# A change to a kernel

A Trainium2 kernel in raw Bass. Each change is traced through the code before it is run; then its result is given, and at the end why.

## The inputs

The reference program's inputs, by name, type and shape:

~~~text
L0_attn_hidden_states: float32 [1, 4096, 256]
L0_attn_position_embeddings: float32 [25, 256]
L0_attn_Wq: float32 [256, 256]
L0_attn_Wk: float32 [256, 256]
L0_attn_Wv: float32 [256, 256]
L0_attn_Wpost: float32 [256, 256]
L0_attn_Wrel: float32 [256, 256]
L0_attn_per_dim_scale: float32 [32]
L0_ffn_norm_weight: float32 [256]
L0_ffn_router_weight: float32 [8, 256]
L0_ffn_gate_up_weight: float32 [8, 1408, 256]
L0_ffn_down_weight: float32 [8, 256, 704]
L0_ffn_residual_alpha: float32 []
~~~

## The kernel

This version passes the check below. Parts that the changes do not touch are left out, as marked.

~~~python
from contextlib import ExitStack
import numpy as np
import concourse.bass as bass
from concourse import mybir
ALU = mybir.AluOpType
ACT = mybir.ActivationFunctionType
F32 = mybir.dt.float32
F32R = mybir.dt.float32r
I32 = mybir.dt.int32
AX_X = mybir.AxisListType.X
P = 128
T, D = 4096, 256
KD = D // P
H, DH = 8, 32
HM = 5
HC = P // DH
CHUNK, PAST = 12, 12
CTX = CHUNK + PAST
NPOS = CTX + 1
SOFTCAP = 50.0
Q_SCALE = DH ** -0.5 / np.log(2.0)
K_SCALE = np.log(1.0 + np.e) / np.log(2.0)
LN_EPS, RMS_EPS = 1e-5, 1e-6
GB = 9
GQ = GB * CHUNK
GK = GQ + PAST
NWIN = 3
NG = -(-(-(-T // CHUNK)) // GB)
LASTT = T - (NG - 1) * GQ
NODD, NEVEN = GB // 2, GB - GB // 2
HK = GK // 2
ORDER = list(range(-1, GB, 2)) + list(range(0, GB, 2))
HV = DH + 1
E, HID = 8, 704
TT = T // P
NB = (2 * T + E * (P - 1)) // P
NB_MIN = 2 * T // P
HALF = HID // 2
HCH = -(-HID // P)
HIDP = HCH * P
GU_COLS = KD * 2 * HID
WC = GU_COLS + HCH * D
# ... lines 43 to 50 left out
NXW = 7
# ... lines 52 to 55 left out
OOB = 2 * T
ALPHA_LO, ALPHA_HI = -0.5, 2.0
C_ID, C_TRI, C_ONE, C_IOTA = 0, P, 2 * P, 3 * P
C_MASK = 4 * P
C_TOK = C_MASK + GQ
C_OOB = C_TOK + TT
C_BLK = C_OOB + 1
# ... lines 63 to 69 stand in the diff
    c[:, C_ID:C_ID + P] = np.eye(P)
    c[:, C_TRI:C_TRI + P] = p[:, None] < p[None, :]
    c[:, C_ONE:C_ONE + P] = 1.0
    c[:, C_IOTA:C_IOTA + P] = p[None, :]
    blk = np.repeat(ORDER, CHUNK)
    before = blk[PAST:][None, :] - blk[:, None]
    c[:GK, C_MASK:C_MASK + GQ] = (before >= 0) & (before <= 1)
    c[:, C_TOK:C_TOK + TT] = P * np.arange(TT)[None, :] + p[:, None] + 1
    c[:, C_OOB] = OOB + 1 + p
    c[:, C_BLK:C_BLK + NB] = P * np.arange(NB)[None, :]
    c[:, C_EXP:C_EXP + E] = np.arange(E)[None, :]
# ... lines 81 to 86 stand in the diff
    with ExitStack() as ctx:
        cursor = [-(-nc.sbuf_base // 32) * 32]
        def sb(name, shape, dt=F32, at=None):
            n = 4 * int(np.prod(shape[1:]))
            if at is None:
                at = cursor[0]
                cursor[0] += -(-n // 32) * 32
            return nc.alloc_sbuf_tensor_at(name, shape, dt, offset=at)
        def sem(name):
            return ctx.enter_context(nc.semaphore(name))
        psum = ctx.enter_context(nc.psum_tensor("psum", [P, 8, 512], F32))
        const = sb("const", [P, NC])
        att_w = sb("att_w", [P, 2, KD, D])
        WQ, WK = range(2)
        vp_w = sb("vp_w", [P, 2, 2, KD, D], F32R)
        WV, WP = range(2)
        rel_bd = sb("rel_bd", [P, KD, HC, NPOS])
# ... lines 104 to 108 left out
        blk_load = sb("blk_load", [1, NB], I32)
        first_blk = sb("first_blk", [1, E], I32)
        in_use = sb("in_use", [1, 2], I32)
        xg = sb("xg", [P, NXG, D])
        ident = const[:, C_ID:C_ID + P]
        tri = const[:, C_TRI:C_TRI + P]
# ... lines 115 to 120 stand in the diff
        w_ring = sb("w_ring", [P, NRING, 2, WC], F32R)
        raw_at = cursor[0]
        raw = sb("raw", [P, NST, PC])
        vp_raw = sb("vp_raw", [P, 2, KD, D], at=raw_at)
        xn_all = sb("xn_all", [P, TT, D], at=ring_at)
        x_all = sb("x_all", [P, TT, D], at=ring_at + 2 * 2 * WC * 4)
        spare = sb("spare", [P, 15, D])
# ... lines 128 to 134 stand in the diff
        for name, n in sizes.items():
            at[name] = arena[:, off:off + n]
            off += n
        win = at["win"].rearrange("p (b d) -> p b d", b=NWIN + 1)
        xw = at["xw"].rearrange("p (b d) -> p b d", b=NXW)
        xnT = at["xnT"].rearrange("p (b k n) -> p b k n", b=2, k=KD)
        qT = at["qT"].rearrange("p (b k n) -> p b k n", b=4, k=KD)
# ... lines 142 to 148 stand in the diff
        res = at["res"].rearrange("p (b d) -> p b d", b=2)
        xv = sb("xv", [P, 2, KD, GK], F32R)
        oT_hi = sb("oT_hi", [P, KD, GK], F32R)
        oT_lo = sb("oT_lo", [P, KD, GK], F32R)
        xT = sb("xT", [P, 2, 2, KD, P], F32R, at=arena_at)
        hT = sb("hT", [P, 2, 2, HCH, P], F32R, at=arena_at + 4 * 4 * KD * P)
        assert 4 * KD * P + 4 * HCH * P <= sum(list(sizes.values())[:list(sizes).index("rep")])
# ... lines 156 to 158 left out
        mv = sb("mv", [P, TT, 2])
        st6 = spare[:, 13, 0:TT * 6].rearrange("p (t n) -> p t n", n=6)
        small = sb("small", [P, 8, TT])
        e8 = sb("e8", [P, 8, E])
        e8i = sb("e8i", [P, 3, E], I32)
        sl_i = sb("sl_i", [P, 4, TT], I32)
# ... lines 165 to 167 left out
        rden = sb("rden", [P, H])
# ... lines 169 to 171 left out
        s_tok = sb("s_tok", [P, TT])
# ... lines 173 to 185 left out
        s_xvl = sem("s_xvl")
        s_oth = sem("s_oth")
        s_x = [sem(f"s_x{i}") for i in range(5)]
# ... lines 189 to 212 left out
        s_ini = sem("s_ini")
        s_win = [sem(f"s_win{i}") for i in range(NWIN + 1)]
        s_xr = [sem(f"s_xr{i}") for i in range(NXW)]
        s_xs = sem("s_xs")
        s_nb = sem("s_nb")
# ... lines 218 to 221 left out
        s_te = sem("s_te")
# ... lines 223 to 225 left out
        s_qe = sem("s_qe")
        s_ke = sem("s_ke")
# ... lines 228 to 231 left out
        s_band = [sem(f"s_band{i}") for i in range(2)]
        s_s = sem("s_s")
        s_th = sem("s_th")
        s_ex = sem("s_ex")
        s_mk = sem("s_mk")
        s_mkd = sem("s_mkd")
# ... lines 238 to 243 stand in the diff
        s_po = sem("s_po")
        s_r2 = sem("s_r2")
        s_out = [sem(f"s_out{i}") for i in range(2)]
        s_g = [sem(f"s_g{i}") for i in range(NXG)]
        s_xt = sem("s_xt")
        s_xte = sem("s_xte")
# ... lines 250 to 253 left out
        s_h = sem("s_h")
        s_ht = sem("s_ht")
        s_hta = sem("s_hta")
        s_htb = sem("s_htb")
        s_htl = sem("s_htl")
        s_dn = sem("s_dn")
# ... lines 260 to 267 stand in the diff
        XCH = TT // 4
        X0 = XCH // 2
        PARTS = [(0, X0), (X0, XCH)] + [(i * XCH, (i + 1) * XCH) for i in range(1, TT // XCH)]
        NRT = 4
        def window(g):
            return g % NWIN if g < NG - 1 else NWIN
        def tokens(g):
            return min((g + 1) * GQ, T) - g * GQ
        def stores(g, b):
            return sum(i % 2 == b for i in range(g + 1))
        def piece(n):
            return E - 1 - n // NPC, slice(n % NPC * PC, (n % NPC + 1) * PC)
        def split_slot(e):
            return e if e < NRING else e % 2
# ... lines 282 to 299 stand in the diff
        def x_bank(b):
            return {0: 4, 1: 5}.get(b, 7)
        def tile_rows(dram, i):
            first, last = PARTS[i]
            return dram[first * P:last * P, :].rearrange("(t p) d -> p t d", p=P)
        def near_rows(g):
            t0 = g * GQ - PAST if g else 0
            end, rows = g * GQ + GQ, []
            while t0 < end:
                n = min(end, (t0 // P + 1) * P) - t0
                rows.append((t0 // P, t0 % P, t0 - (g * GQ - PAST), n))
# ... lines 311 to 322 left out
        def _(sp):
            def load_part(i):
                first, last = PARTS[i]
                sp.dma_start(x_all[:, first:last, :], tile_rows(x, i)).then_inc(s_x[i], 16)
            load_part(0)
            for i in range(HC):
                sp.dma_start(q_scale[DH * i:DH * (i + 1), 1:2], dim_scale).then_inc(s_dim, 16)
            sp.dma_start(const[:, :], const_d).then_inc(s_const, 16)
            load_part(1)
            for i, w in enumerate((wq, wk)):
# ... lines 333 to 350 stand in the diff
                        sp.wait_ge(done[i], 16)
            def load_window(g):
                b = window(g)
                if b < NWIN:
                    sp.wait_ge(s_t, g - NWIN + 1)
                    sp.wait_ge(s_xs, g - NWIN + 1)
                rows_stored(s_xnst, g)
                sp.dma_start(win[0:PAST + tokens(g), b, :],
                             xn_d[g * GQ - PAST:g * GQ + tokens(g), :]).then_inc(s_win[b], 16)
            def load_x(g):
                if g >= NXW:
                    sp.wait_ge(s_r2, g - NXW + 1)
                sp.dma_start(xw[PAST:PAST + tokens(g), g % NXW, :], x[g * GQ:g * GQ + tokens(g), :]).then_inc(
                    s_xr[g % NXW], 16)
            def flat_out(g):
                sp.wait_ge(s_bde, g + 1)
                sp.dma_start(bd_d[g], bd[0:GQ, g % 2, :, :].rearrange("q n h -> q (n h)")).then_inc(s_bdw[g % 2], 16)
            def shift_in(g):
                b = g % 2
                sp.wait_ge(s_bdw[b], 16 * (g // 2 + 1))
                if g >= 2:
                    sp.wait_ge(s_rep, g - 1)
                src = bd_d[g].rearrange("(n c) f -> n (c f)", c=CHUNK)[:, 0:CHUNK * CTX * H].rearrange(
                    "n (c f) -> n c f", c=CHUNK)
                r, half = NODD * CHUNK, PAST * H
                dst = shifted[:, b, :, :, :].rearrange("q a n h -> q (a n h)")
                sp.dma_start(dst[0:r, 0:half], src[0:NODD, :, half:2 * half]).then_inc(s_band[b], 16)
                sp.dma_start(dst[0:r, half:2 * half], src[0:NODD, :, 0:half]).then_inc(s_band[b], 16)
                sp.dma_start(dst[r:GQ, :], src[NODD:GB]).then_inc(s_band[b], 16)
            def load_expert(e, i):
                sp.wait_ge(s_w, 1 + 16 * ((e - NRING) * LPE + i))
                half, cols = i // NPC, slice(i % NPC * PC, (i % NPC + 1) * PC)
                sp.dma_start(w_ring[:, e % NRING, half, cols].bitcast(F32), w_split[e, :, half, cols]).then_inc(s_w, 16)
            load_x(0)
            load_x(1)
            for s in range(NG + NSTEP):
# ... lines 387 to 392 left out
                if 5 <= s:
                    g = s - 5
                    sp.wait_ge(s_r2, g + 1)
                    sp.dma_start(out[g * GQ:g * GQ + tokens(g), :], res[PAST:PAST + tokens(g), g % 2, :]).then_inc(
# ... lines 397 to 399 left out
            sp.wait_ge(s_tab, 7)
            for i in range(PCS):
                sp.wait_ge(s_wst[i], 16 * split_stores(NSPL + i))
            for e in range(NRING, E):
                done = sp.value_load(first_blk[0:1, e - 2:e - 1], min_val=1, max_val=NB)
                sp.wait_ge(s_dn, done)
                for i in range(LPE):
                    load_expert(e, i)
            sp.wait_ge(s_w, 1 + 16 * (E - NRING) * LPE)
            for i in range(2):
                sp.wait_ge(s_out[i], 16 * stores(NG - 1, i))
        @block.gpsimd
        def _(pool):
            def normed(t):
                normalised(pool, t)
                pool.tensor_scalar(x_all[:, t, :], xn_all[:, t, :], s_tok[:, t:t + 1], None, ALU.mult).then_inc(s_nrm, 1)
            def add_x(g):
                pool.wait_ge(s_xr[g % NXW], 16 * (g // NXW + 1))
                pool.wait_ge(s_win[window(g)], 16 * windows(g))
                pool.tensor_tensor(xw[0:GK, g % NXW, :], xw[0:GK, g % NXW, :], win[0:GK, window(g), :],
# ... lines 420 to 431 left out
                    pool.wait_ge(s_xt, b - NXG + 1)
                pool.indirect_dma_start(
                    out=xg[:, b % NXG, :], out_offset=None, in_=nrm_d,
                    in_offset=bass.IndirectOffsetOnAxis(ap=gat_i[:, b:b + 1], axis=0),
                    bounds_check=T - 1, oob_is_err=False).then_inc(s_g[b % NXG], 16)
            pool.memset(win[:, 0, :], 0.0).then_inc(s_ini, 1)
# ... lines 438 to 443 stand in the diff
                               ALU.subtract).then_inc(s_vpl, 1)
            for s in range(NG + 3):
                if s == NG - 1:
                    pool.wait_ge(s_tab, 7)
                    pool.wait_ge(s_nrmst, 16 * (TT // NRT))
                    pool.wait_ge(s_rel, 1)
# ... lines 450 to 453 left out
                if 0 <= s - 3 < NG:
                    g = s - 3
                    pool.wait_ge(s_ex, g + 1)
                    pool.tensor_tensor(ex[0:GK, g % 2, 0:HM, :], ex[0:GK, g % 2, 0:HM, :],
                                       mask.rearrange("p (a n) -> p a n", a=1).to_broadcast([GK, HM, GQ]),
                                       ALU.mult).then_inc(s_mk, 1)
                if s == S_N:
                    pool.wait_ge(s_stok, 1)
                for t in range(NPS * (s - S_N), min(NPS * (s - S_N + 1), TT)) if s >= S_N else ():
# ... lines 463 to 479 left out
                stage(pool, blocks, b, scatter)
            total = pool.value_load(in_use[0:1, 1:2], min_val=16 * NB_MIN, max_val=16 * NB)
            pool.wait_ge(s_sc, total)
        @block.scalar
        def _(act):
            act.wait_ge(s_qs, 1)
# ... lines 486 to 499 stand in the diff
                                   scale=small[:, 2, t:t + 1]).then_inc(s_xn, 1)
            def store_xn(i):
                first, last = PARTS[i]
                normalised(act, min(last, XND) - 1)
                normalised(act, last - 1)
                act.dma_start(tile_rows(xn_d, i), xn_all[:, first:last, :]).then_inc(s_xnst[i], 16)
            def store_normed(i):
                act.wait_ge(s_nrm, (i + 1) * NRT)
                act.dma_start(nrm_d[i * NRT * P:(i + 1) * NRT * P, :].rearrange("(t p) d -> p t d", p=P),
                              x_all[:, i * NRT:(i + 1) * NRT, :]).then_inc(s_nrmst, 16)
# ... lines 510 to 517 left out
            def normed_evac(t):
# ... lines 519 to 521 left out
                act.activation(nrmT[:, t % 2, :, :], psum[:, 4, D:2 * D].rearrange("p (k n) -> p k n", k=KD),
                               ACT.Copy).then_inc(s_nte, 1)
            def round_piece(n):
                e, cols = piece(n)
                if n == NPC:
                    for i in range(len(PARTS)):
                        act.wait_ge(s_xnst[i], 16)
                    act.wait_ge(s_nrm, TT)
                    act.wait_ge(s_nt, TT)
                if e == 2:
                    act.wait_ge(s_nrmst, 16 * (TT // NRT))
                if n >= PCS:
                    act.wait_ge(s_wst[n % PCS], 16 * split_stores(n))
                act.wait_ge(s_raw[n % NST], 16 * (n // NST + 1))
# ... lines 536 to 541 stand in the diff
            act.activation(vp_w[:, HI, :, :, :], vp_raw[:, :, :, :], ACT.Copy).then_inc(s_vph, 1)
            def round_x(b):
                act.wait_ge(s_xt, b + 1)
                if b >= 2:
                    act.wait_ge(s_up, b - 1)
                loaded = act.value_load(blk_load[0:1, b:b + 1], min_val=1, max_val=1 + 16 * LPE * (E - NRING))
                act.wait_ge(s_w, loaded)
                for k in range(KD):
                    ins = act.activation(xT[:, b % 2, HI, k, :], psum[:, x_bank(b), k * P:(k + 1) * P], ACT.Copy,
                                         scale=nwp[:, k:k + 1])
                ins.then_inc(s_xte, 1)
            def evac_x(g):
                act.wait_ge(s_t, g + 1)
                if g:
                    act.wait_ge(s_v, g)
                turned = psum[:, 2, 0:KD * GK].rearrange("p (k n) -> p k n", k=KD)
                act.activation(xv[:, HI, :, :], turned, ACT.Copy)
# ... lines 559 to 571 stand in the diff
                lt = logit_tiles(s)
                for n in pieces(s - 1):
# ... lines 574 to 584 stand in the diff
                if 0 <= s - 3 < NG:
                    g = s - 3
                    act.wait_ge(s_s, g + 1)
                    sc = psum[0:GK, 0:HC, 0:KD * GQ]
                    act.activation(sc, sc, ACT.Tanh, scale=1.0 / SOFTCAP).then_inc(s_th, 1)
                    act.wait_ge(s_th, g + 1)
                    if g >= 2:
                        act.wait_ge(s_pv, g - 1)
                    act.activation(ex[0:GK, g % 2, :, :].rearrange("p (i h) n -> p i (h n)", i=HC), sc, ACT.Exp,
                                   scale=SOFTCAP).then_inc(s_ex, 1)
                if lt:
                    normed_evac(lt[0])
                if 0 <= s - 2 < NG:
                    repeat(s - 2)
# ... lines 599 to 605 stand in the diff
                                   ACT.Copy).then_inc(s_ve, 1)
                if lt:
                    normed_evac(lt[1])
                if s + 1 < NG:
                    evac_x(s + 1)
                if lt:
                    normed_evac(lt[2])
                if s < NG:
                    act.wait_ge(s_q, s + 1)
                    if s >= 4:
                        act.wait_ge(s_s, s - 3)
                    act.activation(qT[:, s % 4, :, :], psum[:, 0, 0:KD * GQ].rearrange("p (k n) -> p k n", k=KD),
                                   ACT.Copy, scale=q_scale[:, 0:1]).then_inc(s_qe, 1)
                if lt:
                    normed_evac(lt[3])
                if s == 0:
# ... lines 622 to 628 stand in the diff
                if s == NG:
                    act.wait_ge(s_xs, NG)
                    round_x(0)
            def silu(b):
                act.wait_ge(s_gt, b + 1)
                if b >= 2:
# ... lines 635 to 637 left out
            def round_h(b):
# ... lines 639 to 641 left out
                act.activation(hT[:, b % 2, HI, :, :].rearrange("p (a k) n -> p a (k n)", a=2),
                               psum[:, 4:6, 0:3 * P], ACT.Copy).then_inc(s_hta, 1)
# ... lines 644 to 649 left out
        def _(dve):
# ... lines 651 to 655 left out
            def row(i, shape):
                return small[:, i, :].rearrange("p (t a) -> p t a", a=1).to_broadcast(shape)
            S8 = [P, TT, E]
            link(dve.memset(rel_bd[:, :, :, :], 0.0))
            dve.wait_ge(s_dim, 16 * HC)
# ... lines 661 to 677 left out
            def tile_stats(first, last):
                for t in range(first, last):
                    for n, part in enumerate(PARTS):
                        if t == part[0]:
                            dve.wait_ge(s_x[n], 16)
                    ins = dve.bn_stats(st6[:, t, :], x_all[:, t, :])
                link(ins)
                for t in range(first, last):
                    ins = dve.bn_aggr(mv[:, t, :], st6[:, t, :])
                link(ins)
            def spread_of(i):
                c = slice(*CHUNKS[i])
                dve.tensor_scalar(small[:, 1, c], var[:, c], LN_EPS, None, ALU.add).then_inc(s_st, 1)
                dve.wait_ge(s_sq, i + 1)
                link(dve.reciprocal(small[:, 2, c], small[:, 0, c]))
                dve.scalar_tensor_tensor(out=small[:, 6, c], in0=mean[:, c], scalar=-1.0, in1=small[:, 2, c],
                                         op0=ALU.mult, op1=ALU.mult).then_inc(s_nb, 1)
            def token_scale():
# ... lines 696 to 698 left out
                dve.wait_ge(s_sq, len(CHUNKS) + 1)
                dve.reciprocal(s_tok[:, :], small[:, 3, :]).then_inc(s_stok, 1)
            for i in range(2):
                tile_stats(*CHUNKS[i])
                spread_of(i)
            def layernorm(t):
                dve.tensor_scalar(xn_all[:, t, :], x_all[:, t, :], mean[:, t:t + 1], small[:, 2, t:t + 1],
                                  ALU.subtract, ALU.mult).then_inc(s_xnd, 1)
            dve.wait_ge(s_small, 16 * 4)
            dve.tensor_tensor(rt_w[:, 1, :, :], rt_w[:, 0, :, :],
                              nwp[:, :].rearrange("p (k a) -> p k a", a=1).to_broadcast([P, KD, E]),
                              ALU.mult).then_inc(s_rtw, 1)
            for k in range(KD):
                dve.wait_ge(s_rel, 1)
                for i in range(HC):
                    dve.tensor_copy(rel_bd[DH * i:DH * (i + 1), k, i, :],
                                    psum[DH * i:DH * (i + 1), 3, k * NPOS:(k + 1) * NPOS]).then_inc(s_qs, 1)
            def routing():
                dve.wait_ge(s_lg, TT)
                dve.wait_ge(s_stok, 1)
                link(dve.tensor_tensor(tile8(0), psum[:, 4, 0:TT * E].rearrange("p (t e) -> p t e", e=E),
                                       s_tok[:, :].rearrange("p (t a) -> p t a", a=1).to_broadcast(S8), ALU.mult))
# ... lines 721 to 727 left out
                eidx = const[:, C_EXP:C_EXP + E].rearrange("p (a e) -> p a e", a=1).to_broadcast(S8)
# ... lines 729 to 758 left out
                link(dve.tensor_copy(tile8(13), psum[:, 4, TT * E:2 * TT * E].rearrange("p (t e) -> p t e", e=E)))
                for e in range(E):
                    ins = dve.tensor_tensor_scan(tile8(14)[:, :, e], ones[:, 0:TT], tile8(13)[:, :, e], 0.0,
# ... lines 762 to 764 left out
                link(dve.tensor_scalar(e8i[:, 0, :], tile8(14)[:, TT - 1, :], float(P - 1), float(P), ALU.add, ALU.max))
# ... lines 766 to 776 left out
                link(dve.tensor_tensor(tile8(14), tile8(14),
                                       e8[:, 2, :].rearrange("p (a e) -> p a e", a=1).to_broadcast(S8), ALU.add))
                link(dve.tensor_tensor(tile8(14), psum[:, 4, 0:TT * E].rearrange("p (t e) -> p t e", e=E), tile8(14),
# ... lines 780 to 791 left out
                link(dve.tensor_tensor(be[:, :, :],
                                       const[0:1, C_BLK:C_BLK + NB].rearrange("p (n a) -> p n a", a=1).to_broadcast(
                                           [1, NB, E]),
                                       e8[0:1, 1, :].rearrange("p (a e) -> p a e", a=1).to_broadcast([1, NB, E]),
# ... lines 796 to 804 left out
                blk = const[:, C_BLK:C_BLK + NB].rearrange("p (a n) -> p a n", a=1).to_broadcast([P, TB, NB])
                pos = iota.rearrange("p (a n) -> p a n", a=1).to_broadcast([P, TB, P])
                def per(a, n):
                    return a.rearrange("p (t a) -> p t a", a=1).to_broadcast([P, TB, n])
                for j in range(NBAT):
                    yield
                    k, t = j * TB // TT, j * TB % TT
                    u = slice(t, t + TB)
# ... lines 813 to 817 left out
                    dve.tensor_tensor(ohb[j % 2][:, :, 0, :], ohb[j % 2][:, :, 0, :],
                                      per(const[:, C_TOK + t:C_TOK + t + TB], NB), ALU.mult).then_inc(s_oh, 1)
                yield
                dve.wait_ge(s_inv, 2 * TT)
# ... lines 822 to 825 left out
                link(dve.tensor_scalar(tab[:, 2, :], tab[:, 0, :], 0.0, const[:, C_OOB:C_OOB + 1], ALU.is_equal,
# ... lines 827 to 844 left out
                                                   op0=ALU.mult, op1=ALU.subtract)
                ins.then_inc(s_xtl, 1)
            route = routing()
            def rest_v(g):
                dve.wait_ge(s_te, g + 1)
                dve.tensor_tensor(xv[:, LO, :, :], psum[:, 2, 0:KD * GK].rearrange("p (k n) -> p k n", k=KD),
# ... lines 851 to 863 stand in the diff
                    g = s - 4
                    dve.wait_ge(s_pv, g + 1)
                    pv = psum[0:GQ, 6, 0:H * HV].rearrange("p (h n) -> p h n", h=H)
                    dve.reciprocal(rden[0:GQ, :], pv[:, :, DH:HV].rearrange("p h n -> p (h n)")).then_inc(s_rc, 1)
                    dve.wait_ge(s_rc, g + 1)
                    if g:
                        dve.wait_ge(s_ot, g)
                    dve.tensor_tensor(o_sb[0:GQ, :, :], pv[:, :, 0:DH],
                                      rden[0:GQ, :].rearrange("p (h n) -> p h n", n=1).to_broadcast([GQ, H, DH]),
                                      ALU.mult).then_inc(s_o, 1)
                if 0 <= s - 3 < NG:
                    g = s - 3
                    dve.wait_ge(s_ex, g + 1)
                    dve.tensor_tensor(ex[0:GK, g % 2, HM:H, :], ex[0:GK, g % 2, HM:H, :],
                                      mask.rearrange("p (a n) -> p a n", a=1).to_broadcast([GK, H - HM, GQ]),
                                      ALU.mult).then_inc(s_mkd, 1)
                if 0 <= s - 5 < NG:
# ... lines 881 to 885 left out
                    dve.tensor_tensor(res[0:GK, g % 2, :], psum[0:GK, 7, 0:D], xw[0:GK, g % NXW, :],
                                      ALU.add).then_inc(s_r2, 1)
                if 0 <= s - 4 < NG:
                    g = s - 4
                    dve.wait_ge(s_ot, g + 1)
                    if g:
                        dve.wait_ge(s_po, g)
                    o_ps = psum[:, 6, 0:KD * GK].rearrange("p (k n) -> p k n", k=KD)
# ... lines 894 to 903 stand in the diff
                        dve.wait_ge(s_s, s - 3)
                    dve.tensor_scalar(kT[:, s % 4, :, :], psum[:, 1, 0:KD * GK].rearrange("p (k n) -> p k n", k=KD),
                                      float(K_SCALE), None, ALU.mult).then_inc(s_ke, 1)
                    dve.wait_ge(s_bd, s + 1)
                    if s >= 2:
# ... lines 909 to 917 stand in the diff
                if s == NG + 3:
                    hidden(0)
                    rest_x(1)
            def rest_h(b):
                dve.wait_ge(s_hta, b + 1)
                dve.tensor_tensor(hT[:, b % 2, LO, :, :].rearrange("p (a k) n -> p a (k n)", a=2), psum[:, 4:6, 0:3 * P],
# ... lines 924 to 928 left out
            def weigh(b):
# ... lines 930 to 932 left out
                dve.tensor_scalar(y[:, b % 2, :], psum[:, 6, 0:D], slot_w[:, b:b + 1], None, ALU.mult).then_inc(s_y, 1)
# ... lines 934 to 940 left out
        def _(pe):
            def mm(out_ap, lhs, rhs, first, last):
                return pe.matmul(out_ap, lhs, rhs, start=first, stop=last)
            def logits(t):
                if t >= 1:
# ... lines 946 to 949 left out
                    for k in range(KD):
                        ins = mm(psum[:, 4, u * E:(u + 1) * E], nrmT[:, u % 2, k, :], rt_w[:, 1, k, :], k == 0, k == KD - 1)
                    ins.then_inc(s_lg, 1)
                if t < TT:
                    normalised(pe, t)
                    for k in range(KD):
                        ins = pe.transpose(psum[:, 4, D + k * P:D + (k + 1) * P], xn_all[:, t, k * P:(k + 1) * P], ident)
                    ins.then_inc(s_nt, 1)
            def count():
                pe.wait_ge(s_cnt, 1)
                hot = spare[:, 12, :]
                mm(psum[:, 4, 0:TT * E], tri, hot, True, True).then_inc(s_cnt, 1)
                mm(psum[:, 4, TT * E:2 * TT * E], ones, hot, True, True).then_inc(s_cnt, 1)
            def tables(j):
                if 0 <= j < NBAT:
                    pe.wait_ge(s_oh, j + 1)
                    for n in range(TB):
                        mm(psum[:, 4, 0:2 * NB], oh[:, j % 2, n, :], ohb[j % 2][:, n, :, :].rearrange("p a n -> p (a n)"),
                           j == 0 and n == 0, j == NBAT - 1 and n == TB - 1).then_inc(s_inv, 1)
            def turn(g):
                pe.wait_ge(s_win[window(g)], 16 * windows(g))
                if g:
                    pe.wait_ge(s_te, g)
                    pe.wait_ge(s_xvl, g)
                if g >= 4:
                    pe.wait_ge(s_ex, g - 3)
                for k in range(KD):
                    ins = pe.matmul(psum[:, 2, k * GK:(k + 1) * GK], win[0:GK, window(g), k * P:(k + 1) * P], perm_in,
                                    start=True, stop=True, is_transpose=True)
                ins.then_inc(s_t, 1)
            def turn_x(b):
# ... lines 981 to 988 left out
                for k in range(KD):
                    ins = pe.transpose(psum[:, x_bank(b), k * P:(k + 1) * P], xg[:, b % NXG, k * P:(k + 1) * P], ident)
                ins.then_inc(s_xt, 1)
            slots = [None] * NB
            def gate_up(b):
                slots[b] = pe.value_load(blk_slot[0:1, b:b + 1], min_val=0, max_val=NRING - 1)
                pe.wait_ge(s_xtl, b + 1)
                for j in (0, 1, 2, 3) if b else (2, 3, 0, 1):
# ... lines 997 to 1000 left out
                    if not b and j == 2:
                        pe.wait_ge(s_ex, NG)
                    for k in range(KD):
                        for px, pw in PASSES:
                            first = (k * 2 * HID) + j * HALF
                            w = w_ring[:, bass.ds(slots[b], 1), pw, first:first + HALF].rearrange("p s n -> p (s n)")
                            ins = mm(psum[:, j, 0:HALF], xT[:, b % 2, px, k, :], w,
# ... lines 1008 to 1013 left out
            def turn_h(b):
# ... lines 1015 to 1018 left out
                for c in range(HCH):
                    ins = pe.transpose(psum[:, 4 + c // 3, (c % 3) * P:(c % 3 + 1) * P], hb[:, b % 2, c * P:(c + 1) * P],
                                       ident)
                ins.then_inc(s_ht, 1)
            def down(b):
# ... lines 1024 to 1028 left out
                for c in range(HCH):
                    for ph, pw in PASSES if c < HCH - 1 else PASSES[:2]:
                        first = GU_COLS + c * D
                        w = w_ring[:, bass.ds(slot, 1), pw, first:first + D].rearrange("p s n -> p (s n)")
                        ins = mm(psum[:, 6, 0:D], hT[:, b % 2, ph, c, :], w,
                                 c == 0 and (ph, pw) == PASSES[0], c == HCH - 1 and (ph, pw) == PASSES[1])
                ins.then_inc(s_dn, 1)
            def values(g):
# ... lines 1037 to 1040 left out
                for h in (*range(HM, H), *range(HM)):
                    if h == 0:
                        pe.wait_ge(s_mk, g + 1)
                    head = HC * (h % KD) + h // KD
                    ins = mm(psum[0:GQ, 6, head * HV:(head + 1) * HV], ex[0:GK, g % 2, h, :], v1[0:GK, g % 5, head, :],
                             True, True)
                ins.then_inc(s_pv, 1)
            def project(g):
                pe.wait_ge(s_ote, g + 1)
                if g:
                    pe.wait_ge(s_r2, g)
                for k in range(KD):
                    for po, pw in PASSES:
                        ins = mm(psum[0:GK, 7, 0:D], (oT_hi, oT_lo)[po][:, k, :], vp_w[:, pw, WP, k, :],
# ... lines 1055 to 1080 stand in the diff
                    ins = pe.matmul(psum[:, 6, k * GK:(k + 1) * GK],
                                    o_sb[0:GK, HC * k:HC * (k + 1), :].rearrange("p h n -> p (h n)"), perm_out,
                                    start=True, stop=True, is_transpose=True)
                ins.then_inc(s_ot, 1)
            def queries_keys(s):
                src = xnT[:, s % 2, :, :]
                pe.wait_ge(s_te, s + 1)
                if s:
                    pe.wait_ge(s_qe, s)
                    pe.wait_ge(s_ke, s)
                if s >= 3:
                    pe.wait_ge(s_ex, s - 2)
                for m in range(KD):
                    for k in range(KD):
                        ins = mm(psum[:, 0, m * GQ:(m + 1) * GQ], att_w[:, WQ, k, m * P:(m + 1) * P],
                                 src[:, k, PAST:GK], k == 0, k == KD - 1)
                ins.then_inc(s_q, 1)
                for m in range(KD):
                    for k in range(KD):
                        ins = mm(psum[:, 1, m * GK:(m + 1) * GK], att_w[:, WK, k, m * P:(m + 1) * P],
                                 src[:, k, :], k == 0, k == KD - 1)
                ins.then_inc(s_k, 1)
            def rows_v(s):
# ... lines 1104 to 1106 left out
                pe.wait_ge(s_xvl, s + 1)
                for k in range(KD):
                    for px, pw in PASSES:
                        ins = mm(psum[0:GK, 5, 0:D], xv[:, px, k, :], vp_w[:, pw, WV, k, :],
                                 k == 0 and (px, pw) == PASSES[0], k == KD - 1 and (px, pw) == PASSES[-1])
                ins.then_inc(s_v, 1)
            def biases(s):
                pe.wait_ge(s_qe, s + 1)
                pe.wait_ge(s_ve, s + 1)
                for k in range(KD):
                    ins = mm(psum[0:GQ, 5, D + k * HC * NPOS:D + (k + 1) * HC * NPOS], qT[:, s % 4, k, :],
# ... lines 1118 to 1122 left out
            for m in range(KD):
                for k in range(KD):
                    ins = mm(psum[:, 3, m * NPOS:(m + 1) * NPOS], wrel_s[:, k, m * P:(m + 1) * P], pos_s[:, k, :],
# ... lines 1126 to 1130 left out
            for s in range(NG + NSTEP):
# ... lines 1132 to 1142 left out
                if s == S_R:
                    logits(TT)
                if 0 <= s - 4 < NG:
                    values(s - 4)
                if s < NG:
                    rows_v(s)
                if lt:
                    logits(lt[1])
                if 0 <= s - 5 < NG:
# ... lines 1152 to 1157 stand in the diff
                    logits(lt[2])
                if s < NG:
                    queries_keys(s)
                if lt:
                    logits(lt[3])
                if s == 0:
                    pe.wait_ge(s_qs, 3 + KD * HC)
                if s < NG:
                    biases(s)
                if s == NG:
                    pe.wait_ge(s_tab, 7)
                    pe.wait_ge(s_nrmst, 16 * (TT // NRT))
# ... lines 1170 to 1179 left out
def weights(gate_up, down):
    w = np.zeros((E, P, WC), gate_up.dtype)
    w[:, :, :GU_COLS] = gate_up.reshape(E, 2 * HID, KD, P).transpose(0, 3, 2, 1).reshape(E, P, GU_COLS)
    dn = np.concatenate([down, down[:, :, HID - REST:]], axis=2)
    w[:, :, GU_COLS:] = dn.reshape(E, D, HCH, P).transpose(0, 3, 2, 1).reshape(E, P, HCH * D)
    return w
def kernel(**inputs):
    import concourse.bacc as _bacc
    from concourse.bass_utils import run_bass_kernel_spmd as _run
    def arr(name):
        return np.asarray(inputs[name])
    def turned(a, *axes):
        return np.ascontiguousarray(np.transpose(a, axes))
    arrays = {
        "x": np.ascontiguousarray(arr("L0_attn_hidden_states").reshape(T, D)),
# ... lines 1195 to 1200 left out
        "dim_scale": np.ascontiguousarray(arr("L0_attn_per_dim_scale").reshape(DH, 1)),
        "norm_w": np.ascontiguousarray(arr("L0_ffn_norm_weight").reshape(1, D)),
        "router_t": turned(arr("L0_ffn_router_weight"), 1, 0),
        "w_raw": weights(arr("L0_ffn_gate_up_weight"), arr("L0_ffn_down_weight")),
        "alpha": np.ascontiguousarray(arr("L0_ffn_residual_alpha").reshape(1, 1)),
        "const": constants(),
# ... lines 1207 to 1209 left out
    args.append(nc.dram_tensor("xn_d", (T, D), F32, kind="Internal").ap())
    args.append(nc.dram_tensor("nrm_d", (T, D), F32, kind="Internal").ap())
    args.append(nc.dram_tensor("bd_d", (NG, GQ, NPOS * H), F32, kind="Internal").ap())
    args.append(nc.dram_tensor("w_split", (E, P, 2, WC), F32, kind="Internal").ap())
    args.append(nc.dram_tensor("out", (T, D), F32, kind="ExternalOutput").ap())
    program(nc, *args)
    r = _run(nc, [{"in_" + n: a for n, a in arrays.items()}], core_ids=[0])
    return r.results[0]["out"].reshape(1, T, D)
~~~

## The check

Each version is built for the chip and then run in the instruction-level simulator with its race detector on. The run must end, and the outputs must be finite and agree with the reference within bounds. A version can fail by a data race, a semaphore race, a deadlock, NaN or inf, wrong values, a read of memory that it has not written, or a refusal by the build. The simulator fills memory that was never written with NaN and refuses most reads of bytes that still belong to an earlier tile.

## Change 1, to the kernel above

~~~diff
--- before.py
+++ after.py
@@ -63,7 +63,8 @@
 C_EXP = C_BLK + NB
 C_IN = C_EXP + E
 C_OUT = C_IN + GK
-NC = C_OUT + GK
+C_REP = C_OUT + GK
+NC = C_REP + GK
 def constants():
     c = np.zeros((P, NC), np.float32)
     p = np.arange(P)
@@ -81,6 +82,8 @@
     row = (blk + 1) * CHUNK + np.tile(np.arange(CHUNK), GB + 1)
     c[row, C_IN + np.arange(GK)] = 1.0
     c[np.arange(GK), C_OUT + np.roll(row, -PAST)] = 1.0
+    key = np.arange(GK)
+    c[:, C_REP:C_REP + GK] = (p % DH)[:, None] == (key // HK * CHUNK + key % CHUNK)[None, :]
     return c
 def program(nc, x, pos_t, wq, wk, wv, wpost, wrel, dim_scale, norm_w, router_t, w_raw, alpha, const_d,
             xn_d, nrm_d, bd_d, w_split, out):
@@ -115,6 +118,7 @@
         ones = const[:, C_ONE:C_ONE + P]
         iota = const[:, C_IOTA:C_IOTA + P]
         mask = const[0:GK, C_MASK:C_MASK + GQ]
+        keys_of = const[:, C_REP:C_REP + GK]
         perm_in = const[0:GK, C_IN:C_IN + GK]
         perm_out = const[0:GK, C_OUT:C_OUT + GK]
         ring_at = cursor[0]
@@ -128,7 +132,7 @@
         def tile8(i):
             return spare[:, i, :].rearrange("p (t e) -> p t e", e=E)
         sizes = dict(win=(NWIN + 1) * D, xnT=2 * KD * GK, qT=4 * KD * GQ, kT=4 * KD * GK, bd=2 * H * NPOS,
-                     shb=2 * H * CTX, rep=H * GK, v1=5 * H * HV, ex=2 * H * GQ, xw=NXW * D, o=D, res=2 * D)
+                     shb=2 * H * CTX, rep=2 * H * DH, relT=2 * KD * GQ, v1=5 * H * HV, ex=2 * H * GQ, xw=NXW * D, o=D, res=2 * D)
         arena_at = cursor[0]
         arena = sb("arena", [P, sum(sizes.values())])
         at, off = {}, 0
@@ -142,7 +146,8 @@
         kT = at["kT"].rearrange("p (b k n) -> p b k n", b=4, k=KD)
         v1 = at["v1"].rearrange("p (b h n) -> p b h n", b=5, h=H)
         bd = at["bd"].rearrange("p (b n h) -> p b n h", b=2, h=H)
-        spread = at["rep"].rearrange("p (h a r n) -> p h a r n", h=H, a=2, n=CHUNK)
+        spread = at["rep"].rearrange("p (b h n) -> p b h n", b=2, h=H)
+        relT = at["relT"].rearrange("p (b k n) -> p b k n", b=2, k=KD)
         shifted = at["shb"].rearrange("p (b a n h) -> p b a n h", b=2, h=H, a=2)
         ex = at["ex"].rearrange("p (b h n) -> p b h n", b=2, h=H)
         o_sb = at["o"].rearrange("p (h n) -> p h n", h=H)
@@ -238,6 +243,8 @@
         s_pv = sem("s_pv")
         s_rc = sem("s_rc")
         s_rep = sem("s_rep")
+        s_rt2 = sem("s_rt2")
+        s_rte = sem("s_rte")
         s_o = sem("s_o")
         s_ot = sem("s_ot")
         s_ote = sem("s_ote")
@@ -260,8 +267,7 @@
         s_y = sem("s_y")
         s_sc = sem("s_sc")
         TPS = 4
-        S_L = 3
-        S_R = TT // TPS + 2
+        S_R = TT // TPS + 1
         S_HOT = S_R + 5
         S_OH = S_R + 11
         NBAT = 2 * TT // TB
@@ -282,18 +288,19 @@
         def split_stores(n):
             return sum(piece(m)[0] >= NRING for m in range(n % PCS, n, PCS))
         NSPL = E * NPC
-        CHUNKS = [(0, X0), (X0, XCH), (XCH, TT)]
-        S_N = 2
+        CHUNKS = [(0, X0), (X0, XCH), (XCH, 2 * XCH), (2 * XCH, TT)]
+        S_N = 3
         NPS = 4
-        XND = XCH + 6
+        XND = XCH
         def normalised(eng, t):
             if t < XND:
                 eng.wait_ge(s_xn, t + 1)
             else:
                 eng.wait_ge(s_xnd, t - XND + 1)
         def logit_tiles(s):
-            first = TPS * (s - 1) if s < S_L else TPS * (s - 2)
-            return range(first, first + TPS) if s >= 1 and s != S_L and first < TT else range(0)
+            return range(TPS * (s - 1), TPS * s) if 1 <= s and TPS * s <= TT else range(0)
+        def late_tiles(s):
+            return range(XCH, 2 * XCH) if s == 1 else range(2 * XCH + 4 * (s - 3), 2 * XCH + 4 * (s - 2)) if 3 <= s <= 6 else ()
         def pieces(s):
             n = s - 4 if s < 8 else s - 6 if s >= 10 else -1
             return range(n, n + 1) if 0 <= n < NSPL else range(0)
@@ -333,18 +340,21 @@
                 sp.dma_start(att_w[:, i, :, :], w.rearrange("(k p) e -> p k e", p=P)).then_inc(s_attw, 16)
             for i, w in enumerate((wv, wpost)):
                 sp.dma_start(vp_raw[:, i, :, :], w.rearrange("(k p) e -> p k e", p=P)).then_inc(s_vpw, 16)
+            load_part(2)
             sp.dma_start(pos_s[:, :, :], pos_t.rearrange("(k p) e -> p k e", p=P)).then_inc(s_rb, 16)
             sp.dma_start(wrel_s, wrel.rearrange("(k p) e -> p k e", p=P)).then_inc(s_rb, 16)
             sp.dma_start(rt_w[:, 0, :, :], router_t.rearrange("(k p) e -> p k e", p=P)).then_inc(s_small, 16)
             for k in range(KD):
                 sp.dma_start(nwp[:, k:k + 1], norm_w[:, k * P:(k + 1) * P].rearrange("a p -> p a")).then_inc(s_small, 16)
             sp.dma_start(al[:, 0:1], alpha.to_broadcast([P, 1])).then_inc(s_small, 16)
-            sp.wait_ge(s_ini, 5)
+            sp.wait_ge(s_ini, 6)
             for g in range(NWIN):
                 for tile, first, row, n in near_rows(g):
                     sp.wait_ge(s_xn, tile + 1)
                     sp.dma_start(win[row:row + n, window(g), :], xn_all[first:first + n, tile, :]).then_inc(
                         s_win[window(g)], 16)
+            for i in range(3, len(PARTS)):
+                load_part(i)
             def rows_stored(done, g):
                 for i, (first, last) in enumerate(PARTS):
                     if max(g * GQ - PAST, 0) < last * P and (g + 1) * GQ > first * P:
@@ -438,6 +448,7 @@
             pool.memset(win[:, NWIN, :], 0.0).then_inc(s_ini, 1)
             pool.memset(v1[:, :, :, DH:HV], 1.0).then_inc(s_ini, 1)
             pool.memset(o_sb[:, :, :], 0.0).then_inc(s_ini, 1)
+            pool.memset(spread[:, :, :, :], 0.0).then_inc(s_ini, 1)
             pool.memset(xw[:, :, :], 0.0).then_inc(s_ini, 1)
             pool.wait_ge(s_vph, 1)
             pool.tensor_tensor(vp_w[:, LO, :, :, :], vp_raw[:, :, :, :], vp_w[:, HI, :, :, :].bitcast(F32),
@@ -486,14 +497,10 @@
             act.activation(q_scale[:, 3:4], q_scale[:, 2:3], ACT.Exp, scale=-1.0).then_inc(s_ea, 1)
             act.wait_ge(s_qs, 2)
             act.activation(q_scale[:, 5:6], q_scale[:, 4:5], ACT.Ln).then_inc(s_ea, 1)
-            for i in range(2, len(PARTS)):
-                first, last = PARTS[i]
-                act.dma_start(x_all[:, first:last, :], tile_rows(x, i)).then_inc(s_x[i], 16)
             def deviation(i):
                 first, last = CHUNKS[i]
                 act.wait_ge(s_st, i + 1)
                 act.activation(small[:, 0, first:last], small[:, 1, first:last], ACT.Sqrt).then_inc(s_sq, 1)
-                act.wait_ge(s_nb, i + 1)
             def normalise(first, last):
                 for t in range(first, last):
                     act.activation(xn_all[:, t, :], x_all[:, t, :], ACT.Identity, bias=small[:, 6, t:t + 1],
@@ -536,6 +543,7 @@
                 act.activation(w_ring[:, split_slot(e), HI, cols], raw[:, n % NST, :], ACT.Copy).then_inc(s_hi, 1)
             for i in range(2):
                 deviation(i)
+                act.wait_ge(s_nb, i + 1)
                 normalise(*CHUNKS[i])
                 store_xn(i)
             act.wait_ge(s_vpw, 32)
@@ -559,13 +567,12 @@
                 act.activation(xnT[:, g % 2, :, :], turned, ACT.Copy).then_inc(s_te, 1)
             def repeat(g):
                 act.wait_ge(s_band[g % 2], 48 * (g // 2 + 1))
-                if g:
-                    act.wait_ge(s_s, g)
-                for a in range(2):
-                    rel = shifted[0:GQ, g % 2, a, :, :].rearrange("p (r n) h -> p h r n", r=1)
-                    ins = act.activation(spread[0:GQ, :, a, :, :],
-                                         rel.to_broadcast([GQ, H, HK // CHUNK, CHUNK]), ACT.Copy)
-                ins.then_inc(s_rep, 1)
+                if g == 0:
+                    act.wait_ge(s_ini, 6)
+                if g >= 2:
+                    act.wait_ge(s_rt2, g - 1)
+                act.activation(spread[0:GQ, g % 2, :, 0:CTX],
+                               shifted[0:GQ, g % 2, :, :, :].rearrange("p a n h -> p h (a n)"), ACT.Copy).then_inc(s_rep, 1)
             act.wait_ge(s_qs, 3)
             evac_x(0)
             for s in range(NG + NSTEP):
@@ -574,11 +581,12 @@
                     load_raw(n + NST)
                 for n in pieces(s):
                     round_piece(n)
-                if s == 2:
+                if s == 1:
                     deviation(2)
+                if s == 3:
+                    deviation(3)
                     act.wait_ge(s_st, len(CHUNKS) + 1)
                     act.activation(small[:, 3, :], small[:, 4, :], ACT.Sqrt).then_inc(s_sq, 1)
-                    normalise(XCH, XND)
                 if s == S_R + 1:
                     act.wait_ge(s_ra, 1)
                     act.activation(tile8(2), tile8(1), ACT.Exp).then_inc(s_ea, 1)
@@ -599,7 +607,7 @@
                 if s < NG:
                     act.wait_ge(s_v, s + 1)
                     if s == 0:
-                        act.wait_ge(s_ini, 5)
+                        act.wait_ge(s_ini, 6)
                     if s >= 5:
                         act.wait_ge(s_pv, s - 4)
                     act.activation(v1[0:GK, s % 5, :, 0:DH], psum[0:GK, 5, 0:D].rearrange("p (h n) -> p h n", h=H),
@@ -622,7 +630,7 @@
                     for n in range(NST):
                         load_raw(n)
                 for i in range(2, len(PARTS)):
-                    if s == i + 2:
+                    if s == (2, 5, 7)[i - 2]:
                         store_xn(i)
                 if 0 <= s - S_N - 1 < TT // NRT:
                     store_normed(s - S_N - 1)
@@ -851,13 +859,10 @@
                                   xv[:, HI, :, :].bitcast(F32), ALU.subtract).then_inc(s_xvl, 1)
             rest_v(0)
             for s in range(NG + NSTEP):
-                if s == 0:
-                    tile_stats(XCH, XCH + 4)
-                if s == 1:
-                    tile_stats(XCH + 8, XCH + 16)
-                if s >= 2:
-                    for t in range(XND + 4 * (s - 2), min(XND + 4 * (s - 1), TT)):
-                        layernorm(t)
+                if s in (1, 2):
+                    tile_stats(XCH * (s + 1), XCH * (s + 2))
+                for t in late_tiles(s):
+                    layernorm(t)
                 if S_R <= s <= S_OH + NBAT:
                     next(route)
                 if 0 <= s - 4 < NG:
@@ -894,10 +899,15 @@
                     dve.tensor_copy(oT_hi[:, :, :], o_ps).then_inc(s_oth, 1)
                     dve.wait_ge(s_oth, g + 1)
                     dve.tensor_tensor(oT_lo[:, :, :], o_ps, oT_hi[:, :, :].bitcast(F32), ALU.subtract).then_inc(s_ote, 1)
+                if 0 <= s - 2 < NG:
+                    g = s - 2
+                    dve.wait_ge(s_rt2, g + 1)
+                    if g >= 2:
+                        dve.wait_ge(s_s, g - 1)
+                    dve.tensor_copy(relT[:, g % 2, :, :],
+                                    psum[:, 3, 0:KD * GQ].rearrange("p (k n) -> p k n", k=KD)).then_inc(s_rte, 1)
                 if s + 1 < NG:
                     rest_v(s + 1)
-                if s == 0:
-                    tile_stats(XCH + 4, XCH + 8)
                 if s < NG:
                     dve.wait_ge(s_k, s + 1)
                     if s >= 4:
@@ -909,9 +919,11 @@
                         dve.wait_ge(s_bdw[s % 2], 16 * (s // 2))
                     dve.tensor_copy(bd[0:GQ, s % 2, :, :],
                                     psum[0:GQ, 5, D:D + H * NPOS].rearrange("p (h n) -> p n h", h=H)).then_inc(s_bde, 1)
-                if s == 1:
-                    tile_stats(XCH + 16, TT)
+                if s == 0:
+                    tile_stats(XCH, 2 * XCH)
                     spread_of(2)
+                if s == 2:
+                    spread_of(3)
                     token_scale()
                 if s == NG:
                     rest_x(0)
@@ -1055,26 +1067,31 @@
                                  k == 0 and (po, pw) == PASSES[0], k == KD - 1 and (po, pw) == PASSES[-1])
                 ins.then_inc(s_po, 1)
             def scores(g):
-                pe.wait_ge(s_rep, g + 1)
                 if g:
                     pe.wait_ge(s_ex, g)
-                for i in (0, 3, 2, 1):
-                    if i == 0:
-                        pe.wait_ge(s_qe, min(g + 3, NG))
-                    if i == 2:
-                        pe.wait_ge(s_te, min(g + 4, NG))
-                        pe.wait_ge(s_xvl, min(g + 4, NG))
-                    if i == 1:
-                        pe.wait_ge(s_ke, min(g + 3, NG))
-                    for k in range(KD):
-                        pe.matmul(psum[0:GK, i, k * GQ:(k + 1) * GQ],
-                                  spread[0:GQ, HC * k + i, :, :, :].rearrange("p a r n -> p (a r n)"),
-                                  ident[0:GQ, 0:GQ], start=k == 0, stop=False, is_transpose=True)
+                pe.wait_ge(s_qe, min(g + 3, NG))
+                pe.wait_ge(s_rte, g + 1)
+                pe.wait_ge(s_te, min(g + 4, NG))
+                pe.wait_ge(s_xvl, min(g + 4, NG))
+                pe.wait_ge(s_ke, min(g + 3, NG))
+                for k in range(KD):
+                    for i in range(HC):
+                        r = slice(DH * i, DH * (i + 1))
+                        mm(psum[0:GK, i, k * GQ:(k + 1) * GQ], keys_of[r, :], relT[r, g % 2, k, :], k == 0, False)
                 for k in range(KD):
                     for i in range(HC):
                         r = slice(DH * i, DH * (i + 1))
                         ins = mm(psum[0:GK, i, k * GQ:(k + 1) * GQ], kT[r, g % 4, k, :], qT[r, g % 4, k, :], False, k == KD - 1)
                 ins.then_inc(s_s, 1)
+            def turn_biases(g):
+                pe.wait_ge(s_rep, g + 1)
+                if g:
+                    pe.wait_ge(s_ex, g)
+                for k in range(KD):
+                    ins = pe.transpose(psum[:, 3, k * GQ:(k + 1) * GQ],
+                                       spread[0:GQ, g % 2, HC * k:HC * (k + 1), :].rearrange("p h n -> p (h n)"),
+                                       ident[0:GQ, 0:GQ])
+                ins.then_inc(s_rt2, 1)
             def turn_out(g):
                 pe.wait_ge(s_o, g + 1)
                 for k in range(KD):
@@ -1152,6 +1169,8 @@
                     project(s - 5)
                 if 0 <= s - 4 < NG:
                     turn_out(s - 4)
+                if 0 <= s - 2 < NG:
+                    turn_biases(s - 2)
                 if s + 1 < NG:
                     turn(s + 1)
                 if lt:
~~~

### Trace

1. Hunks in order.
- `const` gains `C_REP`, GK = 120 columns, viewed as `keys_of`.
- `rep` becomes 2·H·DH = 512 words, and `relT` adds 2·KD·GQ = 432.
- New semaphores are `s_rt2` and `s_rte`.
- `S_L` goes and `S_R` drops by one.
- `CHUNKS` becomes four ranges, `S_N` goes from 2 to 3, and `XND` from 14 to 8. `logit_tiles` loses its gap and `late_tiles` is new.
- SP takes over `load_part(2..4)`.
- Pool adds a sixth `s_ini` memset.
- ACT: `s_nb` waits move, `repeat` writes a compact copy, deviations run at s = 1 and 3, and `store_xn` at 2, 5 and 7.
- DVE: stats and layernorm are rescheduled, and a `relT` copy reads bank 3.
- PE: `scores` uses matmuls with `keys_of`, and `turn_biases` writes bank 3.

2. Space: the arena goes from 960 to 944 words there and const gains 120, so the net is +104 words, 416 bytes per partition. Everything before `rep` sums to 1024+480+864+960+400+384 = 4112, and the assert needs 1024+3072 = 4096. It holds. The full total cannot be formed.

3. Do the new scores give the same bias? Old key order is a·60 + r·12 + n. `keys_of` picks row `key // 60 * 12 + key % 12` = a·12+n, and `repeat` writes columns 0..23 as (a n). After transposition, partition 32i+c of `relT[:, b, k]` holds column c of head HC·k+i, the head paired with `kT[r, ., k]`. Rows 24..31 are zero in both factors: `pool.memset(spread...)` fills them, and ACT waits `s_ini` 6 first. The values agree.

4. Accumulation: in bank i, k=0 has start True and clears the bank's bits over four quadrants (M=120). k=1 has start False on other columns and overwrites there. The kT·qT matmuls then add. This matches the Trainium skill's PSUM page on one `first_mm` per bank with disjoint columns. Within `scores`, each bank is written by one row tile i only, so its different row tiles never share a bank.

5. Bank 3 ordering: could `turn_biases(g)` overwrite scores g-1 still being read? It has `pe.wait_ge(s_ex, g)`, so exp(g-1) is complete. DVE reads after `s_rt2 >= g+1`, and `scores(g)` waits `s_rte >= g+1` before writing bank 3. For g=0 the previous readers are the `rel_bd` copies, covered by the PE wait `s_qs` 3+KD·HC at s=0. For g=37 the same chain holds. Reuse of `spread[b]` waits `s_rt2 >= g-1`; reuse of `relT[b]` waits `s_s >= g-1`. Both cover g-2.

6. Does `turn_biases(s-2)` close a cycle? It needs `repeat(s-2)`, which on ACT follows exp(s-3) and precedes the v evacuation. PE has issued `rows_v(s)`, `project` and `turn_out` before it. DVE's earlier work in the step needs only those. No cycle is visible; the SP lines that issue `shift_in` are left out.

7. Statistics: TT=32, XCH=8. DVE ends step 0 with `spread_of(2)`, waiting `s_sq` 3; ACT gives it at the start of step 1, needing `s_st` 3, which was incremented before the wait. At the end of step 2 `spread_of(3)` and `token_scale` wait `s_sq` 4 and 5, met at ACT step 3 with `s_st` 4 and 5. `late_tiles(1)` = 8..15 gives `s_xnd` 8 for `store_xn(2)` at s=2. Steps 3 and 4 give 16 for s=5, and steps 5 and 6 give 24 for s=7. Those counts close.

8. Is moving Pool's `normed` by one step safe for its consumers? Pool now runs `range(NPS * (s - S_N), min(NPS * (s - S_N + 1), TT))` with `S_N = 3`: s=3 gives tiles 0..3, s=6 gives 12..15, and s=10 gives 28..31. Each increments `s_nrm` once, so 28 is reached in step 9 and 32 only in step 10. Before, step 9 reached 32.

9. One consumer is `round_piece`: `if n == NPC:` then `act.wait_ge(s_nrm, TT)`, that is 32. `pieces(s)` gives n=0..3 for s=4..7, nothing for 8 and 9, and n=4 at s=10. NPC itself stands in left-out lines, so what bounds it? With NPC of 3 or less, the wait for 32 would come at ACT step 7 or earlier in the passing kernel, whose `s_nrm` reaches 32 in Pool step 9 behind exp(6) of ACT step 9; that could not end. WC = 2816+1536 = 4352 does not divide by 5. With 8 there are 64 pieces, the last at s=69, well past NG=38 plus a short tail. NPC=4 gives the last piece n=31 at s=37 and explains the gap before n=4: expert 7 goes to slot 1, and expert 6 to slot 0, where `xn_all` lies.

10. ACT in step 10 runs, in order, `round_piece(4)` and only afterwards, for g=7, `Tanh` and `Exp` with `.then_inc(s_ex, 1)`. At `round_piece(4)`, ACT has issued exp(0)..exp(6), so `s_ex` is 7.

11. Pool in step 10, in printed order: `g = s - 3` = 7, `pool.wait_ge(s_ex, g + 1)` = 8, the mask multiply, and only then the `normed` loop for tiles 28..31. Pool therefore stands at `s_ex >= 8` with `s_nrm` at 28, while ACT stands at `s_nrm >= 32` with `s_ex` at 7. Can anything else raise either? The printed increments of `s_nrm` are only in `normed`, and those of `s_ex` only in exp. Both engines take their streams in order. In the old schedule Pool step 9 waited `s_ex >= 7`, satisfied by ACT step 9, so 32 arrived before ACT step 10 needed it.

12. The other two waits at n=NPC: `s_xnst` was issued by ACT step 7, and `s_nt` 32 comes from `logit_tiles(8)` in step 8. Neither is part of the ring; only `s_nrm` is.

13. Weighing: the bias rewrite closes in values, bank 3 order and buffer reuse. The later `S_N` puts the last four normalised tiles behind exp(7), while ACT demands them before exp(7). That holds on every schedule, resting on NPC=4 inferred in step 9. The expected failure is a standstill at step 10, before any output comparison.

Verdict before the run: it deadlocks (chance of passing: 6 in 100).

### Result

The version deadlocked.

~~~text
DeadlockException: Deadlock detected!
simulate(): machine quiescent with 19 timeline(s) still parked — deadlock:
  core 0 I-2225: parked on SemWait { wait: SyncWait { sync_type: semaphore, id: 134, ant_name: Some("s_nrm"), wait_mode: sem_ge_imm, wait_value: Some(32), wait_reg: None }, receive_overhead_ns: 4 }
  core 0 I-257: parked on SemWait { wait: SyncWait { sync_type: semaphore, id: 178, ant_name: Some("s_bde"), wait_mode: sem_ge_imm, wait_value: Some(11), wait_reg: None }, receive_overhead_ns: 0 }
  core 0 I-4756: parked on SemWait { wait: SyncWait { sync_type: semaphore, id: 145, ant_name: Some("s_ea"), wait_mode: sem_ge_imm, wait_value: Some(3), wait_reg: None }, receive_overhead_ns: 7 }
  core 0 I-7825: parked on SemWait { wait: SyncWait { sync_type: semaphore, id: 193, ant_name: Some("s_o"), wait_mode: sem_ge_imm, wait_value: Some(7), wait_reg: None }, receive_overhead_ns: 29 }
  core 0 I-944: parked on SemWait { wait: SyncWait { sync_type: semaphore, id: 185, ant_name: Some("s_ex"), wait_mode: sem_ge_imm, wait_value: Some(8), wait_reg: None }, receive_overhead_ns: 35 }
[cut]
~~~

## Trying a fix

Steps 8 to 11 found it: the parked `s_nrm` wait for 32 is ACT's, and the `s_ex` wait for 8 is likely Pool's. The cut message fits. Tile 31 must finish in Pool step 9; `NPS = 5` does so and keeps `S_N = 3`, needed by the later `s_stok`.

~~~diff
--- before.py
+++ after.py
@@ -291,5 +291,5 @@
         CHUNKS = [(0, X0), (X0, XCH), (XCH, 2 * XCH), (2 * XCH, TT)]
         S_N = 3
-        NPS = 4
+        NPS = 5
         XND = XCH
         def normalised(eng, t):
~~~

Pool steps 3 to 9 now take 5, 5, 5, 5, 5, 5 and 2 tiles, so `s_nrm` reaches 32 behind only `s_ex` 7. Tiles 20..24 in step 7 and 25..29 in step 8 rest on `late_tiles` of DVE steps 4 to 6, already earlier. `store_normed` counts remain reachable. Space is unchanged. Left-out uses of `NPS`, and a fault after step 10 that the standstill hid, are the remaining risks. Chance of passing: 80 in 100.

The patched version passed the check.

The run confirms that `s_nrm` reaches 32 in time for ACT; the patched version was not run on a chip. It cures the fault and gives up the pace of four tiles a step. "needed by the later `s_stok`" is not shown: `pool.wait_ge(s_stok, 1)` guards the tiles at any `S_N`. Nor is step 9 a must: Pool's mask multiply could follow the tile loop in step 10.

## Why change 1 failed

The rule comes from the code: a wait may not precede, on its own engine, an increment that its partner needs before it can satisfy that wait. In the passing kernel, `S_N = 2` put the last four tiles in Pool step 9, whose `Exp` had already run before ACT began step 10. The Trainium skill describes ACT's queue as strict FIFO, so a chip would hang too (not run).

The trace in hindsight. The forecast was right, and steps 8 to 11 decided it.

Step 6 is false in "DVE's earlier work in the step needs only those": `next(route)` runs earlier, and `routing()` waits `dve.wait_ge(s_lg, TT)` and `dve.wait_ge(s_stok, 1)`. That did not alter the finding.

Step 9 inferred NPC = 4, since its line is left out, and the deadlock that came supports it. Step 6 also rested on left-out `shift_in` calls. The patched version passes with the bias rewrite untouched, which bears out the conclusions of steps 3 to 7 as far as the check goes. The trace named no second fault, and none showed.

To carry over. When a change delays one engine's work by a pipeline step, recount at which step its semaphore reaches each count that is waited for, and check that no consumer waits for such a count ahead of an increment that the delayed engine itself needs before it can reach it.
